# A change to a kernel

A Trainium2 kernel in raw Bass. Each change is traced through the code before it is run; then its result is given, and at the end why.

## The inputs

From the reference program:

~~~python
kernel_name = 'mk_dlrm_tower_d1_rec_r8_fe93c4'
~~~

The reference program's inputs, by name, type and shape:

~~~text
dense_ctx: float32 [2048, 16]
ids: int32 [2048, 27]
tbl_0: float32 [1000, 128]
tbl_1: float32 [1250, 128]
tbl_2: float32 [1000, 128]
tbl_3: float32 [1000, 128]
tbl_4: float32 [12500, 128]
tbl_5: float32 [1250, 128]
tbl_6: float32 [1000, 128]
tbl_7: float32 [1000, 128]
tbl_8: float32 [12500, 128]
tbl_9: float32 [125000, 128]
tbl_10: float32 [12500, 128]
tbl_11: float32 [1000, 128]
tbl_12: float32 [1000, 128]
tbl_13: float32 [12500, 128]
tbl_14: float32 [12500, 128]
tbl_15: float32 [12500, 128]
tbl_16: float32 [1250, 128]
tbl_17: float32 [12500, 128]
tbl_18: float32 [1000, 128]
tbl_19: float32 [12500, 128]
tbl_20: float32 [1000, 128]
tbl_21: float32 [1000, 128]
tbl_22: float32 [1000, 128]
tbl_23: float32 [1000, 128]
tbl_24: float32 [12500, 128]
tbl_25: float32 [1000, 128]
tbl_26: float32 [1000, 128]
W_top1: float32 [367, 512]
b_top1: float32 [512]
W_top2: float32 [512, 256]
b_top2: float32 [256]
W_top3: float32 [256, 1]
~~~

## The kernel

This version passes the check below.

~~~python
from contextlib import ExitStack
import numpy as np
import concourse.bass as bass
from concourse import mybir
F32 = mybir.dt.float32
F32R = mybir.dt.float32r
I32 = mybir.dt.int32
ALU = mybir.AluOpType
ACT = mybir.ActivationFunctionType
B = 2048
F = 27
D = 128
CTX = 16
H1, H2 = 512, 256
P = 128
MT = 256
NM = B // MT
HALF = MT // P
FS = 32
FM = 28
J = FM // 4
ONE_HOT = (20, 21, 22, 23, 25, 26)
ROWS = 1000
TP = 125
TC = ROWS // TP
CG = 4
GT = TC // CG
GATHER = tuple(f for f in range(F) if f not in ONE_HOT)
NX = len(ONE_HOT)
OH_SLOTS = 4
STAGES = 3
def pairs(features):
    return [features[i:i + 2] for i in range(0, len(features), 2)]
OH_UNITS = pairs(ONE_HOT)
QUADS = [GATHER[i:i + 4] for i in range(0, len(GATHER) // 4 * 4, 4)]
REST = GATHER[len(QUADS) * 4:]
assert len(REST) * HALF <= 4
GA_UNITS = [(REST, range(HALF))] * bool(REST) + [(q, [h]) for h in range(HALF) for q in QUADS]
NI = len(OH_UNITS)
NJ = len(GA_UNITS)
PARTS = (range(0, NJ - len(QUADS)), range(NJ - len(QUADS), NJ))
OG_AT = [GT * sum(len(u) for u in OH_UNITS[:n]) for n in range(NI + 1)]
NOG = OG_AT[NI]
assert NOG % OH_SLOTS == 0
NL = 7
NB = 8
BS = MT // NB
NEXT_HOT = {1: 0, 3: 1, 5: 2, 6: 3}
ZP = 4
NG = BS // 4
ORDER = [("ids", 1), ("hot", 0), ("row", 0), ("ids", 2), ("row", 1), ("hot", 1),
         ("layer", 0), ("row", 2), ("layer", 1), ("row", 3), ("hot", 2), ("row", 4),
         ("layer", 2), ("row", 5), ("layer", 3), ("row", 6), ("row", 7), ("layer", 4), ("layer", 5),
         ("row", 8), ("row", 9), ("ids", NI), ("layer", 6), ("gram", 0), ("gram", 1), ("gram", 2), ("row", 10),
         ("gram", 3), ("gram", 4), ("gram", 5), ("gram", 6), ("gram", 7)]
UNITS = [w for w in ORDER if w[0] in ("hot", "row")]
SPLIT_W1 = ("row", 5)
NU = len(UNITS)
assert NU == NI + NJ and NU % 2 == 0
FIRST_HALF = 1 + max(v for v, (kind, n) in enumerate(UNITS) if kind == "hot" or n in PARTS[0])
def known(t):
    return isinstance(t, int)
def build(nc, ids, ids_t, ctx_t, tables, w1z, b1, w2, b2, w3, out):
    ctx = ExitStack()
    with ctx:
        def sb(name, shape, dt=F32):
            return ctx.enter_context(nc.sbuf_tensor(name, shape, dt))
        def sem(name):
            return ctx.enter_context(nc.semaphore(name))
        ident = sb("ident", [P, P])
        row_of = sb("row_of", [P, TC])
        sel = sb("sel", [NX, NX, P], F32R)
        ids_rows = [sb(f"ids_rows{i}", [P, HALF, F], I32) for i in range(2)]
        ids_f = sb("ids_f", [NX, B], F32R)
        stage = sb("stage", [P, J * H1])
        tab_hi = sb("tab_hi", [P, NX, TC, D], F32R)
        tab_lo = sb("tab_lo", [P, NX, TC, D], F32R)
        one_hot = sb("one_hot", [P, OH_SLOTS, CG, MT], F32R)
        rows = sb("rows", [P, NJ, 4, D])
        x = sb("x", [P, MT, FS])
        z = sb("z", [P, J, MT])
        z_hi = sb("z_hi", [P, J, MT], F32R)
        z_lo = sb("z_lo", [P, J, MT], F32R)
        w1_hi = sb("w1_hi", [P, J, H1], F32R)
        w1_lo = sb("w1_lo", [P, J, H1], F32R)
        w2_sb = sb("w2_sb", [P, H1 // P, H2])
        w3_sb = sb("w3_sb", [P, H2 // P])
        b1_sb = sb("b1_sb", [P, H1 // P])
        b2_sb = sb("b2_sb", [P, H2 // P])
        h1 = stage[:, 0:H1 // P * MT].rearrange("p (k b) -> p k b", b=MT)
        h2 = stage[:, H1 // P * MT:(H1 + H2) // P * MT].rearrange("p (k b) -> p k b", b=MT)
        y = sb("y", [1, MT])
        ids_ps = ctx.enter_context(nc.psum_tensor("ids_ps", [P, 2, 512], F32))
        x_ps = ctx.enter_context(nc.psum_tensor("x_ps", [P, 2, 512], F32))
        g_ps = ctx.enter_context(nc.psum_tensor("g_ps", [P, 4, 512], F32))
        ids_loaded = [sem(f"ids_loaded{i}") for i in range(2)]
        idsr_loaded = sem("idsr_loaded")
        tab_loaded = [sem(f"tab_loaded{i}") for i in range(STAGES)]
        tab_hi_done = sem("tab_hi_done")
        tab_lo_done = sem("tab_lo_done")
        w1_loaded = sem("w1_loaded")
        w1_hi_done = sem("w1_hi_done")
        w1_lo_done = sem("w1_lo_done")
        w_loaded = sem("w_loaded")
        ident_zero = sem("ident_zero")
        ident_done = sem("ident_done")
        row_done = sem("row_done")
        const_done = sem("const_done")
        pads_done = sem("pads_done")
        ids_bcast = sem("ids_bcast")
        oh_ready = sem("oh_ready")
        oh_used = sem("oh_used")
        gathered = [sem(f"gathered{j}") for j in range(NJ)]
        transposed = sem("transposed")
        x_out = sem("x_out")
        gram_ready = sem("gram_ready")
        z_act = sem("z_act")
        z_dve = sem("z_dve")
        z_hi_done = sem("z_hi_done")
        z_lo_done = sem("z_lo_done")
        ctx_loaded = sem("ctx_loaded")
        l_ready = sem("l_ready")
        l_out = sem("l_out")
        y_stored = sem("y_stored")
        stage_ids = rows[0:NX, NJ - 4:NJ, :, :].rearrange("p j i d -> p (j i d)").bitcast(I32)
        assert 4 * 4 * D == B
        stage_tab = [stage[0:TP, i * TC * D:(i + 1) * TC * D] for i in range(STAGES)]
        assert STAGES * TC * D <= J * H1
        def flat(table):
            return table.rearrange("p c d -> p (c d)")
        def row_slots(j):
            features, halves = GA_UNITS[j]
            return [(i, f, h) for i, (f, h) in enumerate((f, h) for f in features for h in halves)]
        def macro_tiles(engine, body):
            body(0, True, False)
            with engine.Fori(1, NM - 1) as t:
                body(t, False, False)
            body(NM - 1, False, True)
        def copy_blocks(copy, b, quadrants, signal):
            src = g_ps[:, 2 * (b % 2):2 * (b % 2) + 2, 0:4 * 4 * FM].rearrange("p a (g s j q) -> p a g s j q", g=4, s=4, q=4)
            dst = z[:, :, b * BS:(b + 1) * BS].rearrange("p j (a g s) -> p a g s j", g=4, s=4)
            for s in quadrants:
                for q in range(4):
                    nj = J - 1 if q == 3 else J
                    last = copy(dst[32 * q:32 * q + F, :, :, s, 0:nj], src[32 * s:32 * s + F, :, :, s, 0:nj, q])
            last.then_inc(signal, 1)
        block = ctx.enter_context(nc.Block())
        @block.sync
        def _(sp):
            def load_ids(t, part):
                sp.dma_start(ids_rows[part][:, :, :],
                             ids.rearrange("(c p) f -> p c f", p=P)[:, bass.ds(t * HALF, HALF), :]).then_inc(ids_loaded[part], 16)
            for part in range(2):
                load_ids(0, part)
            for i, f in enumerate(ONE_HOT):
                sp.dma_start(stage_ids[i:i + 1, :], ids_t[f:f + 1, :]).then_inc(idsr_loaded, 16)
            for i in range(NX):
                if i >= STAGES:
                    sp.wait_ge(tab_lo_done, i - STAGES + 1)
                sp.dma_start(stage_tab[i % STAGES],
                             tables[ONE_HOT[i]].rearrange("(p c) d -> p (c d)", c=TC)).then_inc(tab_loaded[i % STAGES], 16)
            sp.dma_start(w2_sb[:, :, :], w2.rearrange("(k p) n -> p k n", p=P)).then_inc(w_loaded, 16)
            with nc.allow_non_contiguous_dma(reason="biases and the last layer's weights, once"):
                sp.dma_start(w3_sb[:, :], w3.rearrange("(k p) n -> p (k n)", p=P)).then_inc(w_loaded, 16)
                sp.dma_start(b1_sb[:, :], b1.rearrange("(k p) -> p k", p=P)).then_inc(w_loaded, 16)
                sp.dma_start(b2_sb[:, :], b2.rearrange("(k p) -> p k", p=P)).then_inc(w_loaded, 16)
            sp.wait_ge(tab_lo_done, NX)
            sp.dma_start(stage[:, :], w1z.rearrange("p j k -> p (j k)")).then_inc(w1_loaded, 16)
            def body(t, first, last):
                for part, units in enumerate(PARTS):
                    for j in units:
                        sp.wait_ge(gathered[j], 16 * len(row_slots(j)) * (t + 1))
                        sp.nop(nofuse=True)
                    load_ids(t + 1, part)
            body(0, True, False)
            with sp.Fori(1, NM - 1) as t:
                body(t, False, False)
        @block.gpsimd
        def _(pool):
            pool.memset(ident[:, :], 0.0).then_inc(ident_zero, 1)
            pool.wait_ge(ident_zero, 1)
            pool.affine_select(out=ident[:, :], in_=ident[:, :], compare_op=ALU.not_equal, fill=1.0,
                               base=0, pattern=[[-1, P]], channel_multiplier=1).then_inc(ident_done, 1)
            pool.iota(row_of[:, :], pattern=[[1, TC]], base=0, channel_multiplier=TC,
                      allow_small_or_imprecise_dtypes=True).then_inc(row_done, 1)
            def body(t, first, last):
                for j in range(NJ):
                    if first and j == NJ - 4:
                        pool.wait_ge(const_done, 2)
                    part = int(j in PARTS[1])
                    if j in (PARTS[0][0], PARTS[1][0]):
                        pool.wait_ge(ids_loaded[part], 16 * t + 16)
                        pool.nop(nofuse=True)
                    if not first:
                        pool.wait_ge(transposed, NJ * (t - 1) + j + 1)
                        pool.nop(nofuse=True)
                    for i, f, h in row_slots(j):
                        pool.indirect_dma_start(
                            out=rows[:, j, i, :], out_offset=None, in_=tables[f][:, :],
                            in_offset=bass.IndirectOffsetOnAxis(ap=ids_rows[part][:, h, f:f + 1], axis=0),
                        ).then_inc(gathered[j], 16)
            macro_tiles(pool, body)
        @block.vector
        def _(dve):
            dve.wait_ge(ident_done, 1)
            dve.tensor_copy(sel[:, :, :], ident[0:NX, 0:NX].unsqueeze(2).to_broadcast([NX, NX, P])).then_inc(const_done, 1)
            dve.wait_ge(idsr_loaded, 16 * NX)
            dve.tensor_copy(ids_f[:, :], stage_ids).then_inc(const_done, 1)
            for i in range(NX):
                dve.wait_ge(tab_hi_done, i + 1)
                dve.tensor_tensor(flat(tab_lo[0:TP, i, :, :]), stage_tab[i % STAGES],
                                  flat(tab_hi[0:TP, i, :, :]).bitcast(F32), ALU.subtract).then_inc(tab_lo_done, 1)
            dve.memset(z[:, :, :], 0.0).then_inc(pads_done, 1)
            dve.memset(x[:, :, F:FS], 0.0).then_inc(pads_done, 1)
            dve.wait_ge(row_done, 1)
            def make_one_hots(t, u, groups):
                for n in groups:
                    at = OG_AT[u] + n
                    dve.wait_ge(ids_bcast, NI * t + u + 1)
                    if not (known(t) and t == 0 and at < OH_SLOTS):
                        dve.wait_ge(oh_used, NOG * t + at - OH_SLOTS + 1)
                    i, c = n // GT, n % GT * CG
                    dve.tensor_tensor(one_hot[0:TP, at % OH_SLOTS, :, :],
                                      ids_ps[0:TP, u % 2, i * MT:(i + 1) * MT].unsqueeze(1).to_broadcast([TP, CG, MT]),
                                      row_of[0:TP, c:c + CG].unsqueeze(2).to_broadcast([TP, CG, MT]),
                                      ALU.is_equal).then_inc(oh_ready, 1)
            def all_groups(u):
                return range(OG_AT[u + 1] - OG_AT[u])
            def split_z(t, part):
                dve.wait_ge(z_hi_done, ZP * t + part + 1)
                cols = slice(part * MT // ZP, (part + 1) * MT // ZP)
                dve.tensor_tensor(z_lo[:, :, cols], z[:, :, cols], z_hi[:, :, cols].bitcast(F32),
                                  ALU.subtract).then_inc(z_lo_done, 1)
            def body(t, first, last):
                for kind, n in ORDER:
                    if kind == "ids" and n < NI:
                        make_one_hots(t, n, all_groups(n))
                        if n == 1 and not first:
                            split_z(t - 1, ZP - 1)
                    elif first and (kind, n) == SPLIT_W1:
                        dve.wait_ge(w1_hi_done, 1)
                        dve.tensor_tensor(flat(w1_lo[:, :, :]), stage[:, :], flat(w1_hi[:, :, :]).bitcast(F32),
                                          ALU.subtract).then_inc(w1_lo_done, 1)
                    elif kind == "gram":
                        dve.wait_ge(gram_ready, NB * t + n + 1)
                        copy_blocks(dve.tensor_copy, n, (3,), z_dve)
                        if n in NEXT_HOT and not last:
                            make_one_hots(t + 1, 0, [NEXT_HOT[n]])
                        if n and n % (NB // ZP) == 0:
                            split_z(t, n * ZP // NB - 1)
            make_one_hots(0, 0, all_groups(0))
            macro_tiles(dve, body)
            split_z(NM - 1, ZP - 1)
        @block.scalar
        def _(act):
            for i in range(NX):
                act.wait_ge(tab_loaded[i % STAGES], 16 * (i // STAGES + 1))
                act.copy(flat(tab_hi[0:TP, i, :, :]), stage_tab[i % STAGES]).then_inc(tab_hi_done, 1)
            def copy_x(t, v):
                kind, n = UNITS[v]
                if kind == "hot":
                    act.wait_ge(oh_used, NOG * t + OG_AT[n + 1])
                    unit, halves = OH_UNITS[n], range(HALF)
                else:
                    act.wait_ge(transposed, NJ * t + n + 1)
                    unit, halves = GA_UNITS[n]
                s0, ns = halves[0] * P, len(halves) * P
                a, b = unit[0], unit[-1]
                assert b - a == (len(unit) - 1) * (unit[1] - a if len(unit) > 1 else 1)
                act.copy(x[:, s0:s0 + ns, a:b + 1:unit[1] - a if len(unit) > 1 else 1],
                         x_ps[:, v % 2, 0:len(unit) * ns].rearrange("p (f b) -> p b f", b=ns)).then_inc(x_out, 1)
            def layer_out(t, n):
                if known(t) and t == 0 and n == 0:
                    act.wait_ge(w_loaded, 16 * 4)
                act.wait_ge(l_ready, NL * t + n + 1)
                ps = g_ps[:, n % 4, 0:MT]
                if n < 4:
                    act.activation(h1[:, n, :], ps, ACT.Relu, bias=b1_sb[:, n:n + 1]).then_inc(l_out, 1)
                elif n < 6:
                    act.activation(h2[:, n - 4, :], ps, ACT.Relu, bias=b2_sb[:, n - 4:n - 3]).then_inc(l_out, 1)
                else:
                    if not (known(t) and t == 0):
                        act.wait_ge(y_stored, 16 * t)
                    act.copy(y[:, :], ps[0:1, :]).then_inc(l_out, 1)
                    act.wait_ge(l_out, NL * t + NL)
                    act.dma_start(out.rearrange("b o -> o b")[:, bass.ds(t * MT, MT)], y[:, :]).then_inc(y_stored, 16)
            def load_context(t):
                act.dma_start(z[96:96 + CTX, J - 1, :], ctx_t[:, bass.ds(t * MT, MT)]).then_inc(ctx_loaded, 16)
            def split_z(t, part):
                act.wait_ge(z_act, NB * t + (part + 1) * NB // ZP)
                act.wait_ge(z_dve, NB * t + (part + 1) * NB // ZP)
                act.wait_ge(ctx_loaded, 16 * t + 16)
                cols = slice(part * MT // ZP, (part + 1) * MT // ZP)
                act.copy(z_hi[:, :, cols], z[:, :, cols]).then_inc(z_hi_done, 1)
            def body(t, first, last):
                v = 0
                for kind, n in ORDER:
                    if first and (kind, n) == SPLIT_W1:
                        act.wait_ge(pads_done, 1)
                        load_context(t)
                        act.wait_ge(w1_loaded, 16)
                        act.copy(flat(w1_hi[:, :, :]), stage[:, :]).then_inc(w1_hi_done, 1)
                    if kind in ("hot", "row"):
                        copy_x(t, v)
                        v += 1
                    elif kind == "layer" and not first:
                        layer_out(t - 1, n)
                        if n == 0:
                            act.wait_ge(z_lo_done, ZP * t)
                            load_context(t)
                    elif kind == "gram":
                        act.wait_ge(gram_ready, NB * t + n + 1)
                        copy_blocks(act.copy, n, (0, 1, 2), z_act)
                        if n and n % (NB // ZP) == 0:
                            split_z(t, n * ZP // NB - 1)
                        elif n == NB - 1:
                            split_z(t, ZP - 1)
            macro_tiles(act, body)
            for n in range(NL):
                layer_out(NM - 1, n)
            act.wait_ge(y_stored, 16 * NM)
        @block.tensor
        def _(pe):
            def broadcast_ids(t, u):
                same_bank = [w for w in range(NI) if w % 2 == u % 2]
                before = same_bank[same_bank.index(u) - 1]
                if before < u:
                    pe.wait_ge(oh_ready, NOG * t + OG_AT[before + 1])
                elif not (known(t) and t == 0):
                    pe.wait_ge(oh_ready, NOG * (t - 1) + OG_AT[before + 1])
                pe.nop(nofuse=True)
                for i in range(len(OH_UNITS[u])):
                    last = pe.matmul(ids_ps[:, u % 2, i * MT:(i + 1) * MT], sel[:, 2 * u + i, :],
                                     ids_f[:, bass.ds(t * MT, MT)], start=True, stop=True)
                last.then_inc(ids_bcast, 1)
            def x_bank_free(t, v):
                if not (known(t) and t == 0 and v < 2):
                    pe.wait_ge(x_out, NU * t + v - 1)
            def hot_unit(t, v, u):
                if known(t) and t == 0:
                    pe.wait_ge(tab_lo_done, 2 * u + 2)
                x_bank_free(t, v)
                for i in range(len(OH_UNITS[u])):
                    dst = x_ps[:, v % 2, i * MT:(i + 1) * MT]
                    for c in range(TC):
                        at = OG_AT[u] + i * GT + c // CG
                        if c % CG == 0:
                            pe.wait_ge(oh_ready, NOG * t + at + 1)
                        hot = one_hot[0:TP, at % OH_SLOTS, c % CG, :]
                        pe.matmul(dst, tab_hi[0:TP, 2 * u + i, c, :], hot, start=(c == 0), stop=False)
                        last = pe.matmul(dst, tab_lo[0:TP, 2 * u + i, c, :], hot, start=False, stop=(c == TC - 1))
                        if c % CG == CG - 1:
                            last.then_inc(oh_used, 1)
            def row_unit(t, v, j):
                x_bank_free(t, v)
                n = len(row_slots(j))
                pe.wait_ge(gathered[j], 16 * n * t + 16 * n)
                for i, _, _ in row_slots(j):
                    last = pe.transpose(x_ps[:, v % 2, i * P:(i + 1) * P], rows[:, j, i, :], ident[:, :])
                last.then_inc(transposed, 1)
            def layer(t, n):
                dst = g_ps[:, n % 4, 0:MT]
                if n < 4:
                    cols = slice(n * P, (n + 1) * P)
                    if n == 0:
                        pe.wait_ge(z_hi_done, ZP * t + ZP)
                    for j in range(J):
                        pe.matmul(dst, w1_hi[:, j, cols], z_hi[:, j, :], start=(j == 0), stop=False)
                    for j in range(J):
                        pe.matmul(dst, w1_lo[:, j, cols], z_hi[:, j, :], start=False, stop=False)
                    if n == 0:
                        pe.wait_ge(z_lo_done, ZP * t + ZP)
                    for j in range(J):
                        last = pe.matmul(dst, w1_hi[:, j, cols], z_lo[:, j, :], start=False, stop=(j == J - 1))
                elif n < 6:
                    cols = slice((n - 4) * P, (n - 3) * P)
                    for k in range(H1 // P):
                        if n == 4:
                            pe.wait_ge(l_out, NL * t + k + 1)
                        last = pe.matmul(dst, w2_sb[:, k, cols], h1[:, k, :], start=(k == 0), stop=(k == H1 // P - 1))
                else:
                    for k in range(H2 // P):
                        pe.wait_ge(l_out, NL * t + 5 + k)
                        last = pe.matmul(dst[0:1, :], w3_sb[:, k:k + 1], h2[:, k, :], start=(k == 0), stop=(k == H2 // P - 1))
                last.then_inc(l_ready, 1)
            def gram_batch(t, b):
                if not (known(t) and t == 0 and b < 2):
                    pe.wait_ge(z_act, NB * t + b - 1)
                    pe.wait_ge(z_dve, NB * t + b - 1)
                for g in range(NG):
                    s0 = b * BS + 4 * g
                    last = pe.matmul(g_ps[:, 2 * (b % 2) + g // 4, (g % 4) * 4 * FM:(g % 4 + 1) * 4 * FM],
                                     x[:, s0:s0 + 4, :].rearrange("p b f -> p (b f)"), x[:, s0:s0 + 4, 0:FM],
                                     start=True, stop=True)
                last.then_inc(gram_ready, 1)
            def body(t, first, last):
                v = 0
                for kind, n in ORDER:
                    if kind == "ids":
                        if n < NI:
                            broadcast_ids(t, n)
                        elif not last:
                            broadcast_ids(t + 1, 0)
                    elif kind == "hot":
                        hot_unit(t, v, n)
                        v += 1
                    elif kind == "row":
                        row_unit(t, v, n)
                        v += 1
                    elif kind == "gram":
                        if first and n == 0:
                            pe.wait_ge(pads_done, 2)
                        if n == 0:
                            pe.wait_ge(x_out, NU * t + FIRST_HALF)
                        elif n == NB // 2:
                            pe.wait_ge(x_out, NU * t + NU)
                        if not first and n < 2:
                            pe.wait_ge(l_out, NL * t - 1 + n)
                        gram_batch(t, n)
                    elif not first:
                        layer(t - 1, n)
            pe.wait_ge(ident_done, 1)
            pe.wait_ge(const_done, 2)
            broadcast_ids(0, 0)
            macro_tiles(pe, body)
            for n in range(NL):
                layer(NM - 1, n)
def w1_rows():
    at = np.full((4, 32, J), F * (F - 1) // 2 + CTX)
    for m in range(F):
        for n in range(m):
            at[m % 4, n, m // 4] = n * F - n * (n + 1) // 2 + m - n - 1
    at[3, 0:CTX, J - 1] = F * (F - 1) // 2 + np.arange(CTX)
    return at.reshape(P, J)
def kernel(**inputs):
    import concourse.bacc as bacc
    from concourse.bass_utils import run_bass_kernel_spmd as run
    nc = bacc.Bacc("TRN2", target_bir_lowering=False, num_devices=1)
    arrays = {}
    def given(name, a):
        a = np.ascontiguousarray(a)
        arrays["in_" + name] = a
        return nc.dram_tensor("in_" + name, a.shape, mybir.dt.from_np(a.dtype), kind="ExternalInput").ap()
    w1 = np.asarray(inputs["W_top1"])
    w1z = np.concatenate([w1, np.zeros((1, H1), w1.dtype)])[w1_rows()]
    ids = np.asarray(inputs["ids"])
    args = [given("ids", ids), given("ids_t", ids.T), given("ctx_t", np.asarray(inputs["dense_ctx"]).T),
            [given(f"tbl_{f}", inputs[f"tbl_{f}"]) for f in range(F)],
            given("w1z", w1z), given("b_top1", inputs["b_top1"]), given("W_top2", inputs["W_top2"]),
            given("b_top2", inputs["b_top2"]), given("W_top3", inputs["W_top3"])]
    out = nc.dram_tensor("out_0", (B, 1), F32, kind="ExternalOutput").ap()
    build(nc, *args, out)
    r = run(nc, [arrays], core_ids=[0])
    return r.results[0]["out_0"]
~~~

## The check

Each version is built for the chip and then run in the instruction-level simulator with its race detector on. The run must end, and the outputs must be finite and agree with the reference within bounds. A version can fail by a data race, a semaphore race, a deadlock, NaN or inf, wrong values, a read of memory that it has not written, or a refusal by the build. The simulator fills memory that was never written with NaN and refuses most reads of bytes that still belong to an earlier tile.

## Change 1, to the kernel above

~~~diff
--- before.py
+++ after.py
@@ -17,47 +17,62 @@
 NM = B // MT
 HALF = MT // P
 FS = 32
-FM = 28
-J = FM // 4
-ONE_HOT = (20, 21, 22, 23, 25, 26)
+J = 4
+GROUPS = -(-F // J)
+ONE_HOT = (11, 12, 20, 21, 22, 23, 25, 26)
 ROWS = 1000
 TP = 125
 TC = ROWS // TP
 CG = 4
 GT = TC // CG
 GATHER = tuple(f for f in range(F) if f not in ONE_HOT)
+COLUMNS = GATHER + ONE_HOT
 NX = len(ONE_HOT)
 OH_SLOTS = 4
 STAGES = 3
 def pairs(features):
     return [features[i:i + 2] for i in range(0, len(features), 2)]
 OH_UNITS = pairs(ONE_HOT)
-QUADS = [GATHER[i:i + 4] for i in range(0, len(GATHER) // 4 * 4, 4)]
-REST = GATHER[len(QUADS) * 4:]
-assert len(REST) * HALF <= 4
-GA_UNITS = [(REST, range(HALF))] * bool(REST) + [(q, [h]) for h in range(HALF) for q in QUADS]
+QUADS = [GATHER[i:i + 4] for i in range(0, len(GATHER), 4)]
+GA_UNITS = [(q, h) for h in range(HALF) for q in QUADS]
 NI = len(OH_UNITS)
 NJ = len(GA_UNITS)
-PARTS = (range(0, NJ - len(QUADS)), range(NJ - len(QUADS), NJ))
+PARTS = (range(0, len(QUADS)), range(len(QUADS), NJ))
 OG_AT = [GT * sum(len(u) for u in OH_UNITS[:n]) for n in range(NI + 1)]
 NOG = OG_AT[NI]
 assert NOG % OH_SLOTS == 0
 NL = 7
 NB = 8
 BS = MT // NB
-NEXT_HOT = {1: 0, 3: 1, 5: 2, 6: 3}
 ZP = 4
 NG = BS // 4
-ORDER = [("ids", 1), ("hot", 0), ("row", 0), ("ids", 2), ("row", 1), ("hot", 1),
-         ("layer", 0), ("row", 2), ("layer", 1), ("row", 3), ("hot", 2), ("row", 4),
-         ("layer", 2), ("row", 5), ("layer", 3), ("row", 6), ("row", 7), ("layer", 4), ("layer", 5),
-         ("row", 8), ("row", 9), ("ids", NI), ("layer", 6), ("gram", 0), ("gram", 1), ("gram", 2), ("row", 10),
+ORDER = [("ids", 1), ("split", 0), ("hot", 0), ("row", 0), ("ids", 2), ("row", 1), ("hot", 1), ("layer", 0),
+         ("row", 2), ("layer", 1), ("ids", 3), ("hot", 2), ("row", 3), ("layer", 2), ("layer", 3),
+         ("row", 4), ("hot", 3), ("ids", NI), ("layer", 4), ("layer", 5),
+         ("row", 5), ("layer", 6), ("gram", 0), ("row", 6), ("gram", 1), ("row", 7), ("gram", 2), ("row", 8), ("row", 9),
          ("gram", 3), ("gram", 4), ("gram", 5), ("gram", 6), ("gram", 7)]
 UNITS = [w for w in ORDER if w[0] in ("hot", "row")]
-SPLIT_W1 = ("row", 5)
+SPLIT_W1 = {3: 0, 4: 1, 5: 2, 6: 3}
 NU = len(UNITS)
 assert NU == NI + NJ and NU % 2 == 0
 FIRST_HALF = 1 + max(v for v, (kind, n) in enumerate(UNITS) if kind == "hot" or n in PARTS[0])
+def cover():
+    at = [[q] for q in range(4)]
+    for r in range(1, GROUPS):
+        for q in range(4):
+            at[q].append((r + 3) % GROUPS if q == (r - 1) % 4 else at[q][-1])
+    return at
+def layers_of(at):
+    ends = [r for r in range(GROUPS) if r == GROUPS - 1 or at[r] != at[r + 1]]
+    return [(min((r + 1) * J, F), at[r]) for r in reversed(ends)]
+assert GROUPS == 7
+COVER = cover()
+PAINT = [layers_of(COVER[q]) for q in range(4)]
+LAYERS = max(len(layers) for layers in PAINT)
+ACT_SAMPLES = [(0, 1) for b in range(NB)]
+DVE_SAMPLES = [tuple(s for s in range(4) if s not in ACT_SAMPLES[b]) for b in range(NB)]
+def copies(samples, b, t=0):
+    return LAYERS * sum(len(s) for s in samples) * t + LAYERS * sum(len(s) for s in samples[:b])
 def known(t):
     return isinstance(t, int)
 def build(nc, ids, ids_t, ctx_t, tables, w1z, b1, w2, b2, w3, out):
@@ -72,7 +87,7 @@
         sel = sb("sel", [NX, NX, P], F32R)
         ids_rows = [sb(f"ids_rows{i}", [P, HALF, F], I32) for i in range(2)]
         ids_f = sb("ids_f", [NX, B], F32R)
-        stage = sb("stage", [P, J * H1])
+        stage = sb("stage", [P, STAGES * TC * D])
         tab_hi = sb("tab_hi", [P, NX, TC, D], F32R)
         tab_lo = sb("tab_lo", [P, NX, TC, D], F32R)
         one_hot = sb("one_hot", [P, OH_SLOTS, CG, MT], F32R)
@@ -89,7 +104,8 @@
         b2_sb = sb("b2_sb", [P, H2 // P])
         h1 = stage[:, 0:H1 // P * MT].rearrange("p (k b) -> p k b", b=MT)
         h2 = stage[:, H1 // P * MT:(H1 + H2) // P * MT].rearrange("p (k b) -> p k b", b=MT)
-        y = sb("y", [1, MT])
+        y = sb("y", [P, B // P])
+        y_rows = sb("y_rows", [B // P, P])
         ids_ps = ctx.enter_context(nc.psum_tensor("ids_ps", [P, 2, 512], F32))
         x_ps = ctx.enter_context(nc.psum_tensor("x_ps", [P, 2, 512], F32))
         g_ps = ctx.enter_context(nc.psum_tensor("g_ps", [P, 4, 512], F32))
@@ -121,29 +137,35 @@
         ctx_loaded = sem("ctx_loaded")
         l_ready = sem("l_ready")
         l_out = sem("l_out")
+        y_turned = sem("y_turned")
+        y_copied = sem("y_copied")
         y_stored = sem("y_stored")
         stage_ids = rows[0:NX, NJ - 4:NJ, :, :].rearrange("p j i d -> p (j i d)").bitcast(I32)
         assert 4 * 4 * D == B
         stage_tab = [stage[0:TP, i * TC * D:(i + 1) * TC * D] for i in range(STAGES)]
-        assert STAGES * TC * D <= J * H1
+        stage_w1 = stage[:, 0:J * H1]
         def flat(table):
             return table.rearrange("p c d -> p (c d)")
         def row_slots(j):
-            features, halves = GA_UNITS[j]
-            return [(i, f, h) for i, (f, h) in enumerate((f, h) for f in features for h in halves)]
+            features, h = GA_UNITS[j]
+            return [(i, f, h) for i, f in enumerate(features)]
         def macro_tiles(engine, body):
             body(0, True, False)
             with engine.Fori(1, NM - 1) as t:
                 body(t, False, False)
             body(NM - 1, False, True)
-        def copy_blocks(copy, b, quadrants, signal):
-            src = g_ps[:, 2 * (b % 2):2 * (b % 2) + 2, 0:4 * 4 * FM].rearrange("p a (g s j q) -> p a g s j q", g=4, s=4, q=4)
+        def copy_blocks(engine, copy, t, b, samples, signal):
+            src = g_ps[:, 2 * (b % 2):2 * (b % 2) + 2, 0:4 * 4 * F].rearrange("p a (g s m) -> p a g s m", g=4, s=4)
             dst = z[:, :, b * BS:(b + 1) * BS].rearrange("p j (a g s) -> p a g s j", g=4, s=4)
-            for s in quadrants:
+            for n, (k, s) in enumerate((k, s) for k in range(LAYERS) for s in samples[b]):
+                if k:
+                    engine.wait_ge(signal, copies(samples, b, t) + n - len(samples[b]) + 1)
                 for q in range(4):
-                    nj = J - 1 if q == 3 else J
-                    last = copy(dst[32 * q:32 * q + F, :, :, s, 0:nj], src[32 * s:32 * s + F, :, :, s, 0:nj, q])
-            last.then_inc(signal, 1)
+                    if k < len(PAINT[q]):
+                        nr, group = PAINT[q][k]
+                        c, nj = group * J, min(J, F - group * J)
+                        last = copy(dst[32 * q:32 * q + nr, :, :, s, 0:nj], src[32 * s:32 * s + nr, :, :, s, c:c + nj])
+                last.then_inc(signal, 1)
         block = ctx.enter_context(nc.Block())
         @block.sync
         def _(sp):
@@ -165,16 +187,26 @@
                 sp.dma_start(b1_sb[:, :], b1.rearrange("(k p) -> p k", p=P)).then_inc(w_loaded, 16)
                 sp.dma_start(b2_sb[:, :], b2.rearrange("(k p) -> p k", p=P)).then_inc(w_loaded, 16)
             sp.wait_ge(tab_lo_done, NX)
-            sp.dma_start(stage[:, :], w1z.rearrange("p j k -> p (j k)")).then_inc(w1_loaded, 16)
+            sp.dma_start(stage_w1, w1z.rearrange("p j k -> p (j k)")).then_inc(w1_loaded, 16)
+            def load_context(t):
+                for q in range(4):
+                    sp.dma_start(z[32 * q + F:32 * q + F + CTX // 4, 0, :],
+                                 ctx_t[q * CTX // 4:(q + 1) * CTX // 4, bass.ds(t * MT, MT)]).then_inc(ctx_loaded, 16)
             def body(t, first, last):
+                if first:
+                    sp.wait_ge(pads_done, 1)
+                else:
+                    sp.wait_ge(z_lo_done, ZP * t)
+                    sp.nop(nofuse=True)
+                load_context(t)
+                if last:
+                    return
                 for part, units in enumerate(PARTS):
                     for j in units:
                         sp.wait_ge(gathered[j], 16 * len(row_slots(j)) * (t + 1))
                         sp.nop(nofuse=True)
                     load_ids(t + 1, part)
-            body(0, True, False)
-            with sp.Fori(1, NM - 1) as t:
-                body(t, False, False)
+            macro_tiles(sp, body)
         @block.gpsimd
         def _(pool):
             pool.memset(ident[:, :], 0.0).then_inc(ident_zero, 1)
@@ -206,13 +238,12 @@
             dve.tensor_copy(sel[:, :, :], ident[0:NX, 0:NX].unsqueeze(2).to_broadcast([NX, NX, P])).then_inc(const_done, 1)
             dve.wait_ge(idsr_loaded, 16 * NX)
             dve.tensor_copy(ids_f[:, :], stage_ids).then_inc(const_done, 1)
-            for i in range(NX):
-                dve.wait_ge(tab_hi_done, i + 1)
-                dve.tensor_tensor(flat(tab_lo[0:TP, i, :, :]), stage_tab[i % STAGES],
-                                  flat(tab_hi[0:TP, i, :, :]).bitcast(F32), ALU.subtract).then_inc(tab_lo_done, 1)
-            dve.memset(z[:, :, :], 0.0).then_inc(pads_done, 1)
-            dve.memset(x[:, :, F:FS], 0.0).then_inc(pads_done, 1)
             dve.wait_ge(row_done, 1)
+            def split_tables(u):
+                for i in range(2 * u, 2 * u + 2):
+                    dve.wait_ge(tab_hi_done, i + 1)
+                    dve.tensor_tensor(flat(tab_lo[0:TP, i, :, :]), stage_tab[i % STAGES],
+                                      flat(tab_hi[0:TP, i, :, :]).bitcast(F32), ALU.subtract).then_inc(tab_lo_done, 1)
             def make_one_hots(t, u, groups):
                 for n in groups:
                     at = OG_AT[u] + n
@@ -234,40 +265,49 @@
             def body(t, first, last):
                 for kind, n in ORDER:
                     if kind == "ids" and n < NI:
+                        if first:
+                            split_tables(n)
                         make_one_hots(t, n, all_groups(n))
-                        if n == 1 and not first:
-                            split_z(t - 1, ZP - 1)
-                    elif first and (kind, n) == SPLIT_W1:
-                        dve.wait_ge(w1_hi_done, 1)
-                        dve.tensor_tensor(flat(w1_lo[:, :, :]), stage[:, :], flat(w1_hi[:, :, :]).bitcast(F32),
+                    elif kind == "split" and not first:
+                        for part in range(ZP):
+                            split_z(t - 1, part)
+                    elif kind == "ids" and not last:
+                        make_one_hots(t + 1, 0, all_groups(0))
+                    elif first and kind == "layer" and n == 2:
+                        dve.memset(z[:, :, :], 0.0).then_inc(pads_done, 1)
+                        dve.memset(x[:, :, F:FS], 0.0).then_inc(pads_done, 1)
+                    elif first and kind == "layer" and n in SPLIT_W1:
+                        j = SPLIT_W1[n]
+                        dve.wait_ge(w1_hi_done, j + 1)
+                        dve.tensor_tensor(w1_lo[:, j, :], stage_w1[:, j * H1:(j + 1) * H1], w1_hi[:, j, :].bitcast(F32),
                                           ALU.subtract).then_inc(w1_lo_done, 1)
                     elif kind == "gram":
                         dve.wait_ge(gram_ready, NB * t + n + 1)
-                        copy_blocks(dve.tensor_copy, n, (3,), z_dve)
-                        if n in NEXT_HOT and not last:
-                            make_one_hots(t + 1, 0, [NEXT_HOT[n]])
-                        if n and n % (NB // ZP) == 0:
+                        copy_blocks(dve, dve.tensor_copy, t, n, DVE_SAMPLES, z_dve)
+                        if last and n and n % (NB // ZP) == 0:
                             split_z(t, n * ZP // NB - 1)
+            split_tables(0)
             make_one_hots(0, 0, all_groups(0))
             macro_tiles(dve, body)
             split_z(NM - 1, ZP - 1)
         @block.scalar
         def _(act):
-            for i in range(NX):
-                act.wait_ge(tab_loaded[i % STAGES], 16 * (i // STAGES + 1))
-                act.copy(flat(tab_hi[0:TP, i, :, :]), stage_tab[i % STAGES]).then_inc(tab_hi_done, 1)
+            def split_tables(u):
+                for i in range(2 * u, 2 * u + 2):
+                    act.wait_ge(tab_loaded[i % STAGES], 16 * (i // STAGES + 1))
+                    act.copy(flat(tab_hi[0:TP, i, :, :]), stage_tab[i % STAGES]).then_inc(tab_hi_done, 1)
             def copy_x(t, v):
                 kind, n = UNITS[v]
                 if kind == "hot":
                     act.wait_ge(oh_used, NOG * t + OG_AT[n + 1])
-                    unit, halves = OH_UNITS[n], range(HALF)
+                    unit, s0, ns = OH_UNITS[n], 0, MT
                 else:
                     act.wait_ge(transposed, NJ * t + n + 1)
-                    unit, halves = GA_UNITS[n]
-                s0, ns = halves[0] * P, len(halves) * P
-                a, b = unit[0], unit[-1]
-                assert b - a == (len(unit) - 1) * (unit[1] - a if len(unit) > 1 else 1)
-                act.copy(x[:, s0:s0 + ns, a:b + 1:unit[1] - a if len(unit) > 1 else 1],
+                    unit, h = GA_UNITS[n]
+                    s0, ns = h * P, P
+                c = COLUMNS.index(unit[0])
+                assert COLUMNS[c:c + len(unit)] == tuple(unit)
+                act.copy(x[:, s0:s0 + ns, c:c + len(unit)],
                          x_ps[:, v % 2, 0:len(unit) * ns].rearrange("p (f b) -> p b f", b=ns)).then_inc(x_out, 1)
             def layer_out(t, n):
                 if known(t) and t == 0 and n == 0:
@@ -279,46 +319,46 @@
                 elif n < 6:
                     act.activation(h2[:, n - 4, :], ps, ACT.Relu, bias=b2_sb[:, n - 4:n - 3]).then_inc(l_out, 1)
                 else:
-                    if not (known(t) and t == 0):
-                        act.wait_ge(y_stored, 16 * t)
-                    act.copy(y[:, :], ps[0:1, :]).then_inc(l_out, 1)
-                    act.wait_ge(l_out, NL * t + NL)
-                    act.dma_start(out.rearrange("b o -> o b")[:, bass.ds(t * MT, MT)], y[:, :]).then_inc(y_stored, 16)
-            def load_context(t):
-                act.dma_start(z[96:96 + CTX, J - 1, :], ctx_t[:, bass.ds(t * MT, MT)]).then_inc(ctx_loaded, 16)
+                    act.copy(y[:, bass.ds(t * HALF, HALF)], ps[:, 0:HALF]).then_inc(l_out, 1)
             def split_z(t, part):
-                act.wait_ge(z_act, NB * t + (part + 1) * NB // ZP)
-                act.wait_ge(z_dve, NB * t + (part + 1) * NB // ZP)
-                act.wait_ge(ctx_loaded, 16 * t + 16)
+                act.wait_ge(z_act, copies(ACT_SAMPLES, (part + 1) * NB // ZP, t))
+                act.wait_ge(z_dve, copies(DVE_SAMPLES, (part + 1) * NB // ZP, t))
+                act.wait_ge(ctx_loaded, 64 * t + 64)
                 cols = slice(part * MT // ZP, (part + 1) * MT // ZP)
                 act.copy(z_hi[:, :, cols], z[:, :, cols]).then_inc(z_hi_done, 1)
             def body(t, first, last):
                 v = 0
                 for kind, n in ORDER:
-                    if first and (kind, n) == SPLIT_W1:
-                        act.wait_ge(pads_done, 1)
-                        load_context(t)
-                        act.wait_ge(w1_loaded, 16)
-                        act.copy(flat(w1_hi[:, :, :]), stage[:, :]).then_inc(w1_hi_done, 1)
+                    if first and kind == "ids" and n < NI:
+                        split_tables(n)
                     if kind in ("hot", "row"):
                         copy_x(t, v)
                         v += 1
                     elif kind == "layer" and not first:
                         layer_out(t - 1, n)
-                        if n == 0:
-                            act.wait_ge(z_lo_done, ZP * t)
-                            load_context(t)
+                    elif kind == "layer" and n in SPLIT_W1:
+                        j = SPLIT_W1[n]
+                        if j == 0:
+                            act.wait_ge(w1_loaded, 16)
+                        act.copy(w1_hi[:, j, :], stage_w1[:, j * H1:(j + 1) * H1]).then_inc(w1_hi_done, 1)
+                    elif kind == "split" and not first:
+                        for part in range(ZP):
+                            split_z(t - 1, part)
                     elif kind == "gram":
                         act.wait_ge(gram_ready, NB * t + n + 1)
-                        copy_blocks(act.copy, n, (0, 1, 2), z_act)
-                        if n and n % (NB // ZP) == 0:
+                        copy_blocks(act, act.copy, t, n, ACT_SAMPLES, z_act)
+                        if last and n and n % (NB // ZP) == 0:
                             split_z(t, n * ZP // NB - 1)
-                        elif n == NB - 1:
-                            split_z(t, ZP - 1)
+            split_tables(0)
             macro_tiles(act, body)
+            split_z(NM - 1, ZP - 1)
             for n in range(NL):
                 layer_out(NM - 1, n)
-            act.wait_ge(y_stored, 16 * NM)
+            act.wait_ge(y_turned, 1)
+            act.copy(y_rows[:, :], g_ps[0:B // P, 0, 0:P]).then_inc(y_copied, 1)
+            act.wait_ge(y_copied, 1)
+            act.dma_start(out.rearrange("(i p) o -> i (p o)", p=P), y_rows[:, :]).then_inc(y_stored, 16)
+            act.wait_ge(y_stored, 16)
         @block.tensor
         def _(pe):
             def broadcast_ids(t, u):
@@ -379,18 +419,20 @@
                             pe.wait_ge(l_out, NL * t + k + 1)
                         last = pe.matmul(dst, w2_sb[:, k, cols], h1[:, k, :], start=(k == 0), stop=(k == H1 // P - 1))
                 else:
-                    for k in range(H2 // P):
-                        pe.wait_ge(l_out, NL * t + 5 + k)
-                        last = pe.matmul(dst[0:1, :], w3_sb[:, k:k + 1], h2[:, k, :], start=(k == 0), stop=(k == H2 // P - 1))
+                    pe.wait_ge(l_out, NL * t + 6)
+                    for h in range(HALF):
+                        for k in range(H2 // P):
+                            last = pe.matmul(dst[:, h:h + 1], h2[:, k, h * P:(h + 1) * P], w3_sb[:, k:k + 1],
+                                             start=(k == 0), stop=(k == H2 // P - 1))
                 last.then_inc(l_ready, 1)
             def gram_batch(t, b):
                 if not (known(t) and t == 0 and b < 2):
-                    pe.wait_ge(z_act, NB * t + b - 1)
-                    pe.wait_ge(z_dve, NB * t + b - 1)
+                    pe.wait_ge(z_act, copies(ACT_SAMPLES, b - 1, t) if b else copies(ACT_SAMPLES, NB - 1, t - 1))
+                    pe.wait_ge(z_dve, copies(DVE_SAMPLES, b - 1, t) if b else copies(DVE_SAMPLES, NB - 1, t - 1))
                 for g in range(NG):
                     s0 = b * BS + 4 * g
-                    last = pe.matmul(g_ps[:, 2 * (b % 2) + g // 4, (g % 4) * 4 * FM:(g % 4 + 1) * 4 * FM],
-                                     x[:, s0:s0 + 4, :].rearrange("p b f -> p (b f)"), x[:, s0:s0 + 4, 0:FM],
+                    last = pe.matmul(g_ps[:, 2 * (b % 2) + g // 4, (g % 4) * 4 * F:(g % 4 + 1) * 4 * F],
+                                     x[:, s0:s0 + 4, :].rearrange("p b f -> p (b f)"), x[:, s0:s0 + 4, 0:F],
                                      start=True, stop=True)
                 last.then_inc(gram_ready, 1)
             def body(t, first, last):
@@ -417,7 +459,7 @@
                         if not first and n < 2:
                             pe.wait_ge(l_out, NL * t - 1 + n)
                         gram_batch(t, n)
-                    elif not first:
+                    elif kind == "layer" and not first:
                         layer(t - 1, n)
             pe.wait_ge(ident_done, 1)
             pe.wait_ge(const_done, 2)
@@ -425,12 +467,21 @@
             macro_tiles(pe, body)
             for n in range(NL):
                 layer(NM - 1, n)
+            pe.wait_ge(l_out, NL * NM)
+            pe.transpose(g_ps[0:B // P, 0, 0:P], y[:, :], ident[:, :]).then_inc(y_turned, 1)
 def w1_rows():
-    at = np.full((4, 32, J), F * (F - 1) // 2 + CTX)
-    for m in range(F):
-        for n in range(m):
-            at[m % 4, n, m // 4] = n * F - n * (n + 1) // 2 + m - n - 1
-    at[3, 0:CTX, J - 1] = F * (F - 1) // 2 + np.arange(CTX)
+    unused = F * (F - 1) // 2 + CTX
+    at = np.full((4, 32, J), unused)
+    for q in range(4):
+        for n in range(F):
+            group = COVER[q][n // J]
+            for j in range(min(J, F - group * J)):
+                m = group * J + j
+                if group != n // J or n < m:
+                    a, b = sorted((COLUMNS[n], COLUMNS[m]))
+                    at[q, n, j] = a * F - a * (a + 1) // 2 + b - a - 1
+        at[q, F:F + CTX // 4, 0] = F * (F - 1) // 2 + np.arange(q * CTX // 4, (q + 1) * CTX // 4)
+    assert sorted(at[at < unused]) == list(range(unused))
     return at.reshape(P, J)
 def kernel(**inputs):
     import concourse.bacc as bacc
~~~

### Trace

1. The diff in order.
   - Constants: `J` 7→4, `GROUPS` 7, eight one-hot features, `COLUMNS`. There are five quads, so `NJ`=10, `NI`=4, `NOG`=16. `ORDER` is new, `SPLIT_W1` is a map, and `COVER`/`PAINT`/`copies` are added.
   - Buffers: `stage` is 3072 floats, `y` is [128,16], `y_rows` is [16,128].
   - Semaphores: `y_turned` and `y_copied` are added, and `z_act`/`z_dve` now count (layer, sample) steps.
   - `copy_blocks`: painted in layers, split by sample.
   - SP: takes over `load_context` (4 DMAs, 64 per tile) and runs the last tile too.
   - DVE and ACT: table splits, w1 splits and z splits are spread through the body.
   - PE: layer 6 puts samples on partitions, gram width is `F`, and one transpose ends the kernel.
   - Host: `w1_rows` is rewritten.

2. Space per partition: tables 65536, x 32768, rows 20480, one_hot 16384, w1 16384, z trio 12288, stage 12288, ids_f 8192, sel 4096, w2 4096, and about 1.6 KB of small tensors. The sum is about 194 KB, against about 208 KiB (212992 B) usable. h1 and h2 need 1536 floats and `stage_w1` needs 2048, both within 3072.

3. Units: 14 = `NI`+`NJ`, even. `FIRST_HALF` comes from hot 3 at v=8, so it is 9. Rows 0..4 (samples 0..127) are at v≤7. Gram 0 waits `x_out` 14t+9 and batches 0..3 read samples 0..127. Gram 4 waits 14t+14. Rows 5..9 write samples 128..255, disjoint from what grams 0..3 read.

4. Cover by hand: q0 = [0,4,4,4,4,1,1], q1 = [1,1,5,5,5,5,2], q2 = [2,2,2,6,6,6,6], q3 = [3,3,3,3,0,0,0]. Over r=0..6 this lists 28 group pairs, each unordered pair once, diagonals included. Diagonals keep only `n < m`. The index formula on sorted feature numbers is the old one, and 351+16=367 meets the assert.

5. Painting: q0 is (27,1),(20,4),(4,0); q1 is (27,2),(24,5),(8,1); q2 is (27,6),(12,2); q3 is (27,0),(16,3). `LAYERS`=3. Row n ends with group `COVER[q][n//4]`. Group 6 has nj=3; slot j=3 of q2 rows 12..26 stays at the memset zero with a zero weight row.

6. Do overlapping layers race on one engine? With two samples, (k=1,s=first) has n=2 and waits base+1, the step (0, first). For k=2, n=4 waits base+3, the step (1, first). `last` exists at k=2, since q0 and q1 have three layers. Closed by `engine.wait_ge(signal, copies(samples, b, t) + n - len(samples[b]) + 1)`.

7. PSUM during the copies: ACT reads partitions 0..58 and DVE 64..122 of the same banks. The Trainium skill's PSUM page says different quadrants of one bank may be accessed together. Sixteen 27-wide blocks take 432 of 512 columns. Operands start at 32q or 32s and span at most 27 rows.

8. PE reuse of gram banks: b=0 waits `copies(…, NB - 1, t - 1)`, 42 steps into tile t-1, so batch 6 is evacuated. b=1 waits `copies(…, 0, t)`, so batch 7 is. b=2 waits for batch 0. Both signals are waited.

9. ACT lost `act.wait_ge(z_lo_done, ZP * t)`. Could its gram copies overwrite z while DVE still forms z_lo of t-1? ACT waits `gram_ready` 8t+1. PE reaches gram 0 of t only after layer(t-1,0), which waited for all four `z_lo_done` of t-1. So the old reads are finished. DVE's own copies follow its splits, which waited for ACT's read through `z_hi_done`.

10. z_hi and z_lo reuse: ACT rewrites z_hi in body t after `layer_out(t-2,6)`, past all PE reads. DVE rewrites z_lo after `gram_ready` of t-1, which PE signalled after layers t-2. On the last tile, splits at n=2,4,6 take parts 0,1,2 and part 3 follows the loop. By then layers of tile 6 are through.

11. Context: partitions 32q+27..32q+30 in slot 0 are outside the 27 painted rows. SP waits `pads_done` 1 first, later `z_lo_done` 4t. The consumer waits 64t+64, the full sum of four DMAs, and the next four are issued only after `z_lo_done`. No later increment can fill an earlier count.

12. Can the SP chain stall? load_context(t) needs DVE's split in body t, after one-hots of unit 1. Those need `oh_used` 16t+1..16t+4 from PE hot 0, whose inputs were made in the prior body. ids for t were requested in body t-1. ACT's split needs context t-1, loaded earlier. No cycle.

13. First trip, tables: DVE and ACT split 0,1 before the loop, then 2,3 / 4,5 / 6,7 at ids 1, 2, 3. SP's refill i waits `tab_lo_done` i-2, giving 4 for i=6 and 5 for i=7. PE hot u waits 2u+2. ACT's ids 2 split follows copies of hot 0 and row 0, and neither needs tables 4,5. `oh_used` 1..4 lets DVE past unit 1. All advance.

14. One-hots ahead: unit 0 of t+1 waits `oh_used` 16t+13..16, supplied by hot 3, before PE's ids 4 broadcast. That broadcast waits `oh_ready` 16t+12, so unit 2 has left bank 0. ids 3 waits 16t+8, so unit 1 has left bank 1.

15. w1: its DMA follows `tab_lo_done` 8, reached at DVE ids 3. ACT splits at layers 3..6, DVE follows j by j. h1 overwrites stage only in body 1, after z_hi, which waited for `z_dve` steps issued after all w1_lo splits. PE's w1_lo reads are covered by the same chain.

16. Pads: DVE memsets both at layer 2; PE's first gram waits `pads_done` 2. Copies into z wait for that gram.

17. Row loads: units 4 and 9 have three features; the gather waits use `len(row_slots(j))`. `stage_ids` uses rows 6..9, and Pool waits `const_done` 2 at j=6.

18. Layer 6: stationary [128,128] from h2, moving [128,1], output columns h=0,1 of bank 2. Does the second start damage column 0? The Trainium skill's PSUM page says it clears bits over the bank, not data, and group 0 is already complete. `l_out` 7t+6 covers both h2 chunks. Gram 1 waits 7t for banks 2,3; gram 0 waits 7t-1, covering layers 4 and 5.

19. Output: column 2t+h holds samples 256t+128h+p. All 16 columns are written before `l_out` 56. The transpose gives [16,128], bank 0 is idle, `y_turned` and `y_copied` order copy and DMA, and the rearrangement matches.

20. Ranking: no fault was found. The riskiest new access is ACT's write of z at gram 0 without its former wait. It is closed by PE's `pe.wait_ge(z_lo_done, ZP * t + ZP)` before the gram. Remaining doubt lies in builder limits on dynamic waits and the register-offset write of `y`, which the printed lines do not settle. The forecast is a pass.

Verdict before the run: it passes the check (chance of passing: 85 in 100).

### Result

The version passed the check.

## Why change 1 passed

A near version failed with a data race:

~~~text
PsumBankConflict: PSUM bank conflict (core 0): Activation READ(g_ps) and the earlier DVE READ(g_ps) both use PSUM bank 4, partitions 64-95, and nothing orders them: the earlier instruction is DVE instruction #34 and engine Activation is only synchronized with DVE instructions through #28.
Prior Instruction I-696 : DVE TensorCopy out=[dt.float32@z_set+32770:[[1024, 27], [4, 8], [256, 4]]] in=[dt.float32@g_ps_set+131134:[[2048, 27], [512, 2], [108, 4], [1, 4]]] 
Current Instruction I-1439 : ACT TensorCopy out=[dt.float32@z_set+65538:[[1024, 27], [4, 8], [256, 3]]] in=[dt.float32@g_ps_set+131150:[[2048, 27], [512, 2], [108, 4], [1, 3]]] 
~~~

From that version to this one (the hunks that bear on the fault; 5 others are left out):

~~~diff
--- before.py
+++ after.py
@@ -71,6 +70,8 @@
 PAINT = [layers_of(COVER[q]) for q in range(4)]
 LAYERS = max(len(layers) for layers in PAINT)
-ACT_BLOCKS = [(s, q) for s in range(4) for q in range(4) if s < 2 or s == 2 and q >= 2]
-DVE_BLOCKS = [(s, q) for s in range(4) for q in range(4) if (s, q) not in ACT_BLOCKS]
+ACT_SAMPLES = [(0, 1) for b in range(NB)]
+DVE_SAMPLES = [tuple(s for s in range(4) if s not in ACT_SAMPLES[b]) for b in range(NB)]
+def copies(samples, b, t=0):
+    return LAYERS * sum(len(s) for s in samples) * t + LAYERS * sum(len(s) for s in samples[:b])
 def known(t):
     return isinstance(t, int)
@@ -154,11 +155,11 @@
                 body(t, False, False)
             body(NM - 1, False, True)
-        def copy_blocks(engine, copy, t, b, blocks, signal):
+        def copy_blocks(engine, copy, t, b, samples, signal):
             src = g_ps[:, 2 * (b % 2):2 * (b % 2) + 2, 0:4 * 4 * F].rearrange("p a (g s m) -> p a g s m", g=4, s=4)
             dst = z[:, :, b * BS:(b + 1) * BS].rearrange("p j (a g s) -> p a g s j", g=4, s=4)
-            for k in range(LAYERS):
+            for n, (k, s) in enumerate((k, s) for k in range(LAYERS) for s in samples[b]):
                 if k:
-                    engine.wait_ge(signal, LAYERS * NB * t + LAYERS * b + k)
-                for s, q in blocks:
+                    engine.wait_ge(signal, copies(samples, b, t) + n - len(samples[b]) + 1)
+                for q in range(4):
                     if k < len(PAINT[q]):
                         nr, group = PAINT[q][k]
@@ -280,8 +284,6 @@
                     elif kind == "gram":
                         dve.wait_ge(gram_ready, NB * t + n + 1)
-                        copy_blocks(dve, dve.tensor_copy, t, n, DVE_BLOCKS, z_dve)
-                        if n in NEXT_HOT and not last:
-                            make_one_hots(t + 1, 0, [NEXT_HOT[n]])
-                        if n and n % (NB // ZP) == 0:
+                        copy_blocks(dve, dve.tensor_copy, t, n, DVE_SAMPLES, z_dve)
+                        if last and n and n % (NB // ZP) == 0:
                             split_z(t, n * ZP // NB - 1)
             split_tables(0)
@@ -340,13 +342,15 @@
                             act.wait_ge(w1_loaded, 16)
                         act.copy(w1_hi[:, j, :], stage_w1[:, j * H1:(j + 1) * H1]).then_inc(w1_hi_done, 1)
+                    elif kind == "split" and not first:
+                        for part in range(ZP):
+                            split_z(t - 1, part)
                     elif kind == "gram":
                         act.wait_ge(gram_ready, NB * t + n + 1)
-                        copy_blocks(act, act.copy, t, n, ACT_BLOCKS, z_act)
-                        if n and n % (NB // ZP) == 0:
+                        copy_blocks(act, act.copy, t, n, ACT_SAMPLES, z_act)
+                        if last and n and n % (NB // ZP) == 0:
                             split_z(t, n * ZP // NB - 1)
-                        elif n == NB - 1:
-                            split_z(t, ZP - 1)
             split_tables(0)
             macro_tiles(act, body)
+            split_z(NM - 1, ZP - 1)
             for n in range(NL):
                 layer_out(NM - 1, n)
~~~

The place where it could most easily break is the split of one gram batch between ACT and DVE. Both engines start their copies at the same `gram_ready` count and read the same two `g_ps` banks, with nothing ordering one against the other. Each sample `s` sits at partitions from 32s, and the source is `src[32 * s:32 * s + nr, ...]`.

Here `ACT_SAMPLES = [(0, 1) for b in range(NB)]`, and `DVE_SAMPLES` is the complement, so ACT stays in quadrants 0 and 1 and DVE in 2 and 3. No quadrant is shared.

The near version divided sample 2 by destination: ACT took `s == 2 and q >= 2`, DVE the rest. Its message matches. I-696 reads offset 131134 = 64·2048 + 62, sample 2 at column 8, for q=1. I-1439 reads 131150 = 64·2048 + 78, sample 2 at column 24, for q=2. Both are in bank 4, partitions 64-95.

The deciding rule is in the message and in the Trainium skill's PSUM page: two engines in one bank × quadrant at once collide, reads against reads included, while different quadrants do not. The first kernel used whole quadrants too, `(0, 1, 2)` against `(3,)`.

The trace in hindsight. The forecast was right. Step 7 decided it: ACT on partitions 0..58 and DVE on 64..122 of the same banks, with the quadrant rule cited; both ranges recount correctly. Step 20 ranks ACT's write of `z` at gram 0 as the riskiest access, while the near failure was in what step 7 closed. The ordering argued in step 9, whose line step 20 quotes, still holds, because PE passes `z_lo_done` 4t before gram 0. The pass settles step 20's doubts for the builder and simulator: the waits on loop values and the register-offset write of `y` were accepted. A chip run is not run.

To carry over. When evacuation of one PSUM bank is divided between ScalarE and VectorE without an order between them, check the source partitions of each instruction: the division must fall on 32-partition quadrants of the source, whatever the destinations, since even two reads collide.
